# A change to a kernel

A Trainium2 kernel in raw Bass. Each change is traced through the code before it is run; then its result is given, and at the end why.

## The inputs

From the reference program:

~~~python
kernel_name = 'mk_flamingo_gated_d4_seqx_r8_ae5a50'
~~~

The reference program's inputs, by name, type and shape:

~~~text
x: float32 [4, 256, 128]
ctx_1024: float32 [4, 256, 128]
mask_BxS2_ff1: float32 [4, 256]
mask_BxS2_ik0: int32 [4, 256]
g_xattn: float32 [4]
g_ffn: float32 [4]
L0_xattn_Wq: float32 [128, 128]
L0_xattn_bq: float32 [128]
L0_xattn_Wk: float32 [128, 128]
L0_xattn_bk: float32 [128]
L0_xattn_Wv: float32 [128, 128]
L0_xattn_bv: float32 [128]
L0_xattn_Er: float32 [256, 8]
L0_ffn_Wr: float32 [128, 8]
L0_ffn_br: float32 [8]
L0_ffn_W1: float32 [8, 128, 512]
L0_ffn_b1: float32 [8, 512]
L0_ffn_W2: float32 [8, 128, 512]
L0_ffn_b2: float32 [8, 512]
L0_ffn_W3: float32 [8, 512, 128]
L0_ffn_b3: float32 [8, 128]
L1_xattn_Wq: float32 [128, 128]
L1_xattn_bq: float32 [128]
L1_xattn_Wk: float32 [128, 128]
L1_xattn_bk: float32 [128]
L1_xattn_Wv: float32 [128, 128]
L1_xattn_bv: float32 [128]
L1_ffn_clip_x: float32 [1]
L1_ffn_clip_down: float32 [1]
L1_ffn_w_gate: float32 [352, 128]
L1_ffn_w_up: float32 [352, 128]
L1_ffn_w_down: float32 [128, 352]
L2_xattn_WQ: float32 [128, 128]
L2_xattn_WK: float32 [128, 128]
L2_xattn_WV: float32 [128, 128]
L2_xattn_WO: float32 [128, 128]
L2_ffn_W1: float32 [8, 128, 256]
L2_ffn_b1: float32 [8, 256]
L2_ffn_W2: float32 [8, 256, 128]
L2_ffn_b2: float32 [8, 128]
L2_ffn_Wg: float32 [128, 8]
L2_ffn_bg: float32 [8]
L3_xattn_gamma_x: float32 [128]
L3_xattn_beta_x: float32 [128]
L3_xattn_gamma_l: float32 [128]
L3_xattn_beta_l: float32 [128]
L3_xattn_Wq: float32 [128, 512]
L3_xattn_Wkv: float32 [128, 1024]
L3_xattn_Wo: float32 [512, 128]
L3_ffn_gate_w: float32 [128, 8]
L3_ffn_Wu: float32 [8, 128, 32]
L3_ffn_Wv: float32 [8, 128, 32]
L3_ffn_Wo: float32 [8, 32, 128]
~~~

## The kernel

This version passes the check below. Parts that the changes do not touch are left out, as marked.

~~~python
from contextlib import ExitStack
import concourse.bass as bass
import numpy as np
from concourse import mybir
F32 = mybir.dt.float32
BF16 = mybir.dt.bfloat16
F32R = mybir.dt.float32r
U32 = mybir.dt.uint32
I32 = mybir.dt.int32
ALU = mybir.AluOpType
ACT = mybir.ActivationFunctionType
AX = mybir.AxisListType
RMAX = bass.bass_isa.ReduceOp.max
P = 128
NB, S, D = 4, 256, 128
NT = NB * S // P
TOK = NB * S
# ... lines 18 to 20 left out
E = 8
NH3, DH3 = 8, 64
CI, NI = 88, 4
# ... lines 24 to 30 stand in the diff
NB8 = 16 * NH3 * (DH3 + 1) + WIDE - (DH3 + 1)
BIG = 1e30
ROUND = 1.5 * 2.0 ** 23
# ... lines 34 to 36 left out
SLICE8 = float(DH) ** -0.5
# ... lines 38 to 42 left out
UNITS = {0: UNITS8, 1: UNITS1, 2: UNITS8, 3: UNITS3}
# ... lines 44 to 48 left out
def _tile3(i, behind):
    return LAST[3].index(i - WEIGH - behind) if i - WEIGH - behind in LAST[3] else None
def _plan_misc():
    m = []
    def add(name, n, who):
        m.extend((f"{name}.{i}", who) for i in range(n))
    add("k0", 2, "A"); add("ln0", 2, "A"); add("q0", 2, "A"); add("v0", 2, "V")
    add("k2", 2, "A"); add("qer", STAGE, "A")
# ... lines 57 to 67 stand in the diff
    for c in range(4):
        for n in range(2):
            m.append((f"kl.{c}.{n}", "A")); m.append((f"q3.{c}.{n}", "A"))
    for t in range(NT):
        m.append((f"vl.{t}", "AV"[t % 2]))
    for i in range(N3 + WEIGH + 13):
        m.extend((f"{name}.{_tile3(i, behind)}", who) for behind, name, who in STEPS3 if _tile3(i, behind) is not None)
# ... lines 75 to 78 left out
def build(nc, I, out):
    with ExitStack() as ctx:
        def sb(name, shape, dt=F32):
            return ctx.enter_context(nc.sbuf_tensor(name, shape, dt))
        def sem(name):
            return ctx.enter_context(nc.semaphore(name))
# ... lines 85 to 90 left out
        xnT = sb("xnT", [P, TOK])
# ... lines 92 to 100 left out
        cwB = arenaA[:, 0:8192].rearrange("p (e t) -> p e t", e=E)
# ... lines 102 to 104 left out
        wh = place("wh", at_b, [P, 2, 1536])
        wl = place("wl", at_b + 4 * 3072, [P, 2, 1536])
        hh = place("hh", at_b + 4 * 6144, [P, 2, 512])
        hl = place("hl", at_b + 4 * 7168, [P, 2, 512])
# ... lines 109 to 115 left out
        ring = sb("ring", [P, 2, 1536])
# ... lines 117 to 132 left out
        Sx = sb("Sx", [P, 2, 512])
        PR = sb("PR", [P, 2, 512])
        PT = sb("PT", [P, 2, 512])
        sg = sb("sg", [P, 2, 512])
# ... lines 137 to 144 left out
        cwT = sb("cwT", [E, TOK])
# ... lines 146 to 159 left out
        veps = sb("veps", [P, NT])
        rstd = sb("rstd", [P, NT])
# ... lines 162 to 167 stand in the diff
        rw = sb("rw", [P, 4, NT])
        oh = sb("oh", [P, 2, NT, E])
        cw = sb("cw", [P, NT, E])
# ... lines 171 to 176 left out
        def arrives(name, tile, group):
            group = group or name
            if group not in group_sem:
                group_sem[group] = sem("ld_" + group)
# ... lines 181 to 185 left out
        ident = load("ident", [P, P]); maskf = load("maskf", [P, S]); iota = load("iota", [P, E])
# ... lines 187 to 200 left out
        gb1 = load("gb1", [P, E, 2], group="experts2"); gb2 = load("gb2", [E, D], group="experts2")
# ... lines 202 to 211 left out
        ps = ctx.enter_context(nc.psum_tensor("ps", [P, 8, 512], F32))
        SC = [ps[:, 0, :], ps[:, 1, :]]
        TP = [ps[:, 2, :], ps[:, 3, :]]
        OB = [ps[:, 4, :], ps[:, 5, :]]
        MB = [ps[:, 6, :], ps[:, 7, :]]
# ... lines 217 to 220 left out
        ld_x, ld_ctx, ld_ctxT, ld_er, ld_mrow = (sem("ld_" + n) for n in ("x", "ctx", "ctxT", "er", "mrow"))
        stats_ready, moments_ready, variance_ready = sem("stats_ready"), sem("moments_ready"), sem("variance_ready")
        rstd_ready, rows_normed, x_updated = sem("rstd_ready"), sem("rows_normed"), sem("x_updated")
        misc_ready, misc_emptied_v, misc_emptied_a = sem("misc_ready"), sem("misc_emptied_v"), sem("misc_emptied_a")
        v_step, g_step = sem("v_step"), sem("g_step")
        nbq_ready, gates_ready = sem("nbq_ready"), sem("gates_ready")
        sig_exp, pool_consts = sem("sig_exp"), sem("pool_consts")
        kparts_ready, qparts_ready, erparts_ready = sem("kparts_ready"), sem("qparts_ready"), sem("erparts_ready")
        keys_rounded, keys_left, es_loaded = sem("keys_rounded"), sem("keys_left"), sem("es_loaded")
        kp_stored, qp_stored, ks_loaded, qs_loaded = ([sem(f"{n}{f}") for f in range(2)] for n in
                                                      ("kp_stored", "qp_stored", "ks_loaded", "qs_loaded"))
        rel_stored = [sem(f"rel_stored{i}") for i in range(STAGE)]
        rel_loaded = [sem(f"rel_loaded{i}") for i in range(SKEW)]
        rel_masked = sem("rel_masked")
        scores_ready, min_ready, probs_ready = sem("scores_ready"), sem("min_ready"), sem("probs_ready")
        probsT_ready, pv_done, out_read = sem("probsT_ready"), sem("pv_done"), sem("out_read")
        probsT_copied = {"V": sem("probsT_copied_v"), "A": sem("probsT_copied_a")}
        weights_scaled = sem("weights_scaled")
        xmax_ready, xmax_all, xq_ready = sem("xmax_ready"), sem("xmax_all"), sem("xq_ready")
        hmax_ready, hmax_all = sem("hmax_ready"), sem("hmax_all")
        hscale_ready, hscaled, hclipped = sem("hscale_ready"), sem("hscaled"), sem("hclipped")
# ... lines 242 to 249 stand in the diff
        heads_ready, pair_hi, pair_lo = sem("heads_ready"), sem("pair_hi"), sem("pair_lo")
        silu3, s3_ready, out_stored = sem("silu3"), sem("s3_ready"), sem("out_stored")
        block = ctx.enter_context(nc.Block())
        def loaded(eng, *names):
            for n in names:
                eng.wait_ge(loads[n][1], 16 * group_size[loads[n][2]])
        def emptied(eng, name):
            i = AT[name]
            eng.wait_ge(misc_emptied_v if MISC[i][1] == "V" else misc_emptied_a, EMPTIED[i])
        def filled(eng, name):
            eng.wait_ge(misc_ready, AT[name] + 1)
            return MB[AT[name] % 2]
        def copied(eng, u):
            eng.wait_ge(probsT_copied[COPIER[u]], sum(c == COPIER[u] for c in COPIER[:u + 1]))
        def store_parts(eng, parts_ready, parts, store, stored, n, f):
            for a in range(NPART):
                if parts_ready is qparts_ready:
                    eng.wait_ge(qparts_ready, NPART * (2 * n + f) + a + 1)
                elif a == 0:
                    eng.wait_ge(kparts_ready, 2 * n + f + 1)
                eng.dma_start(store[n, f, a].rearrange("d h t -> h d t"),
                             parts[:, a, 512 * f:512 * f + 512]).then_inc(stored[f], 16)
        def stack_keys(eng, n, f):
            eng.wait_ge(kp_stored[f], 16 * NPART * (n + 1))
            src = bass.AP(kpd.tensor, kpd[n, f].offset, [[0, NPART], [NH * 512, NPART * DH], [1, NH * 512]])
            eng.dma_start(KS[:, f].rearrange("p h t -> p (h t)"), src).then_inc(ks_loaded[f], 16)
        def hidden2(j):
            k = j % 2
# ... lines 278 to 285 stand in the diff
                    (qh3[:, s, :], ql3[:, s, :], QT3[:, c, t * P:(t + 1) * P]))
        def bc(ap, n):
            return ap.unsqueeze(2).to_broadcast([ap.shape[0], ap.shape[1], n])
        @block.sync
        def _(sp):
# ... lines 291 to 307 left out
            def experts(layer, e):
                m, s = moe[layer], e % 2
                if e >= 2:
                    sp.wait_ge(m["w_lo"], PIECES[layer] * (e - 1))
                if layer == 0:
                    sp.dma_start(ring[:, s, 0:512], I["f1"][e]).then_inc(m[f"raw{s}"], 16)
# ... lines 314 to 324 left out
            def spread_coefficients(i, e):
                if e < E:
                    sp.dma_start(cwB[:, e, :], cwd[i, e].partition_broadcast(P)).then_inc(cw_loaded[e], 16)
# ... lines 328 to 360 left out
            for n in ("br0", "br2"):
# ... lines 362 to 365 left out
            for n in ("wq1", "wq2", "wv2", "wo2", "maski", "wr2", "gb1", "gb2"):
                fetch(n, I[n])
            sp.dma_start(ctxr[:], I["ctx"].rearrange("(t p) d -> p t d", p=P)).then_inc(ld_ctx, 16)
# ... lines 369 to 374 stand in the diff
                experts(0, e)
                if e < 4:
                    sp.wait_ge(scores_ready, N8)
                    stack_keys(sp, 1, e - 2)
            sp.wait_ge(moe[0]["up"], JOBS[0] * E)
# ... lines 380 to 385 left out
            sp.wait_ge(scores_ready, BASE[3])
            for n in ("wq3", "wkv3", "wo3", "wuv", "wf3"):
# ... lines 388 to 394 stand in the diff
                experts(2, e)
            HALF = DH3 // 2
            for c in range(4):
                emptied(sp, f"kc.{c}.1")
# ... lines 399 to 406 left out
        def _(pool):
            nc.gpsimd.memset(ones[:], 1.0).then_inc(pool_consts, 1)
            nc.gpsimd.memset(mhalf[:], -0.5).then_inc(pool_consts, 1)
            nc.gpsimd.memset(V9[:, :, :, DH:DH + 1], 1.0).then_inc(pool_consts, 1)
            nc.gpsimd.memset(v9[:, NT * NH * (DH + 1):], 0.0).then_inc(pool_consts, 1)
# ... lines 412 to 417 stand in the diff
                ins.then_inc(g_step, 1)
                pool.wait_ge(g_step, count[0])
            def rsqrt(n):
                for f in range(2):
                    s = slice(4 * f, 4 * f + 4)
                    pool.wait_ge(variance_ready, 2 * n + f + 1)
                    nc.gpsimd.tensor_tensor(rstd[:, s], veps[:, s], mhalf[:, s], ALU.pow).then_inc(rstd_ready, 1)
            def split_keys(name, k, parts, i):
# ... lines 426 to 428 left out
                nc.gpsimd.tensor_tensor(k[:, s], k[:, s], parts[:, 0, s], ALU.subtract).then_inc(keys_left, 1)
                pool.wait_ge(keys_rounded, (3, 4, 7, 8)[i])
                nc.gpsimd.tensor_tensor(parts[:, 2, s], k[:, s], parts[:, 1, s], ALU.subtract).then_inc(kparts_ready, 1)
            pool.wait_ge(pool_consts, 2)
# ... lines 433 to 437 left out
            for r in range(N8):
                w = UNITS8[r][3]
                pool.wait_ge(rel_loaded[r % SKEW], 16 * (r // SKEW + 1))
# ... lines 441 to 468 stand in the diff
            nc.gpsimd.partition_all_reduce(amxg, amx, P, RMAX).then_inc(xmax_all, 1)
            pool.wait_ge(hmax_ready, 1)
            nc.gpsimd.partition_all_reduce(amhg, amh, P, RMAX).then_inc(hmax_all, 1)
            pool.wait_ge(hscale_ready, 1)
            v = h1[0:CI, :, 512:1024]
            nc.gpsimd.tensor_scalar(v, v, ish[0:CI, :], ROUND, ALU.mult, ALU.add).then_inc(hscaled, 1)
# ... lines 475 to 486 stand in the diff
            rsqrt(7)
            rsqrt(8)
# ... lines 489 to 496 left out
            def silu_denominator(t):
                pool.wait_ge(silu3, 4 * t + 1)
                nc.gpsimd.tensor_scalar(sg[:, 1, 0:256], sg[:, 1, 0:256], 1.0, None, ALU.add).then_inc(silu3, 1)
            def expert_rows(t):
# ... lines 501 to 507 left out
                nc.gpsimd.tensor_tensor(Sx[:, 0, 0:256].rearrange("p (e r) -> p e r", e=E),
                                        w.rearrange("p (e r) -> p e r", e=E),
                                        bc(cw[:, t, :], 32), ALU.mult).then_inc(s3_ready, 1)
            def rest_of_pair(g):
                for k, (hi, lo, raw) in enumerate(pair(g)):
                    pool.wait_ge(pair_hi, 2 * g + k + 1)
                    nc.gpsimd.tensor_tensor(lo, raw, hi.bitcast(F32), ALU.subtract).then_inc(pair_lo, 1)
# ... lines 515 to 522 left out
        def _(act):
            def take(name, dst, func=ACT.Copy, **kw):
                bank = filled(act, name)
                nc.scalar.activation(dst, bank, func, **kw).then_inc(misc_emptied_a, 1)
# ... lines 527 to 535 left out
            def exps(layer, i):
                _, _, g, w = UNITS[layer][i]
# ... lines 538 to 542 left out
                for k in range(g):
                    ins = nc.scalar.activation(PR[:, u % 2, k * w:(k + 1) * w], src[:, k * w:(k + 1) * w], ACT.Exp,
                                               bias=smin[:, u % 2, k:k + 1], scale=-1.0)
# ... lines 546 to 558 left out
            def finished_tile(i):
# ... lines 560 to 577 left out
                if t is not None:
# ... lines 579 to 581 left out
                    nc.scalar.activation(Sx[:, 1, 0:256], bank[:, 0:256], ACT.Copy).then_inc(misc_emptied_a, 1)
# ... lines 583 to 594 left out
            def round_piece(layer, e, k):
                m, s, a = moe[layer], e % 2, PIECE * k
                if k == 0:
                    act.wait_ge(m[f"raw{s}"], (48 if layer == 0 else 32) * (e // 2 + 1))
                    if e >= 2:
                        act.wait_ge(m["up" if layer == 0 else "gate"], JOBS[layer] * (e - 1))
                if e >= 2 and a >= (1024 if layer == 0 else 256):
                    act.wait_ge(m["down"], JOBS[layer] * (e - 1))
                nc.scalar.activation(wh[:, s, a:a + PIECE], ring[:, s, a:a + PIECE], ACT.Copy).then_inc(m["w_hi"], 1)
            def next_piece(layer, j):
                e, k = j // JOBS[layer], j % JOBS[layer]
                if e + 1 < E and k in PIECE_AT[layer]:
                    round_piece(layer, e + 1, PIECE_AT[layer].index(k))
# ... lines 608 to 616 stand in the diff
                    if j < E * 8:
                        e, c = j // 8, j // 2 % 4
                        act.wait_ge(m["gate"], j + 1)
                        if j >= 2:
                            act.wait_ge(m["mixed"], j - 1)
# ... lines 622 to 660 stand in the diff
                nc.scalar.activation(parts[:, 0, s], bank, ACT.Identity, **kw).then_inc(keys_rounded, 1)
                nc.scalar.activation(k[:, s], bank, ACT.Identity, **kw).then_inc(misc_emptied_a, 1)
# ... lines 663 to 666 left out
            act.wait_ge(pool_consts, 7)
# ... lines 668 to 677 left out
            nc.scalar.activation(sg2, clips[:], ACT.Exp, scale=-1.0).then_inc(sig_exp, 1)
# ... lines 679 to 685 left out
            halves("k1", k1f, ACT.Identity, bias=b1[:, 1:2])
            for r in range(STAGE, LEAD):
                rel(r)
            attention(0)
            for k in range(PIECES[0]):
# ... lines 691 to 700 stand in the diff
                    ins = nc.scalar.activation(V9[:, 4 * n + k, :, 0:DH],
                                               bank[:, 128 * k:128 * k + 128].rearrange("p (h e) -> p h e", h=NH),
                                               ACT.Copy)
                ins.then_inc(misc_emptied_a, 1)
            load_table(ACT.Exp)
            halves("ln2", xnT)
            act.wait_ge(nbq_ready, 2)
            halves("q1", qf, ACT.Identity, bias=nbq1, scale=-SLICE8)
# ... lines 709 to 725 left out
            nc.scalar.activation(h1q[0:CI, :, 0:512], h1[0:CI, :, 0:512], ACT.Identity, bias=minus_round[0:CI, :]) \
                .then_inc(hq_ready0, 1)
            halves("ln4", xnT)
            halves("q2", qf, scale=-SLICE8)
            attention(2)
            halves("oT2", xnT)
            for k in range(PIECES[2]):
# ... lines 733 to 742 stand in the diff
                    nc.scalar.activation(KT3[:, c, 2 * n:2 * n + 2, 0:S], bank.rearrange("p (b t) -> p b t", b=2),
                                         ACT.Copy).then_inc(misc_emptied_a, 1)
            act.wait_ge(vones, 2)
            def values(kind):
                for t in range(0, NT, 1 if kind == "vc" else 2):
                    k = 4 * (t // 2) + 2 * (kind == "vl") + t % 2
                    bank = filled(act, f"{kind}.{t}")
                    nc.scalar.activation(VX[:, k, :, 0:DH3], bank.rearrange("p (h e) -> p h e", h=NH3),
                                         ACT.Copy).then_inc(misc_emptied_a, 1)
            values("vc")
            for c in range(4):
                for n in range(2):
                    bank = filled(act, f"kl.{c}.{n}")
                    nc.scalar.activation(KT3[:, c, 2 * n:2 * n + 2, S:2 * S], bank.rearrange("p (b t) -> p b t", b=2),
                                         ACT.Copy).then_inc(misc_emptied_a, 1)
# ... lines 758 to 765 left out
        def _(dve):
            count = [0]
            def link(ins):
                count[0] += 1
                ins.then_inc(v_step, 1)
                dve.wait_ge(v_step, count[0])
# ... lines 772 to 820 left out
            def minima(layer, i):
                t, _, g, w = UNITS[layer][i]
# ... lines 823 to 848 left out
                    nc.vector.tensor_copy(PT[:, u % 2, :], TP[u % 2]).then_inc(probsT_copied["V"], 1)
# ... lines 850 to 901 left out
            def finished_tile(i):
# ... lines 903 to 925 left out
                if t is not None:
# ... lines 927 to 930 left out
                    nc.vector.tensor_tensor(rw[:, 0, t:t + 1], lmx[:, t, 1:2], lmx[:, t, 0:1], ALU.subtract) \
                        .then_inc(router_in, 1)
# ... lines 933 to 937 left out
                if t is not None:
                    dve.wait_ge(router_exp, 2 + t + 1)
# ... lines 940 to 946 left out
                if t is not None:
# ... lines 948 to 950 left out
                    link(nc.vector.tensor_copy(sg[:, 1, 256:512], bank[:, 0:256]))
                    nc.vector.tensor_tensor(Sx[:, 1, 256:512], bank[:, 256:512], sg[:, 1, 256:512], ALU.mult) \
                        .then_inc(misc_emptied_v, 1)
                for n in range(2):
                    t = _tile3(i, 8 + n)
                    if t is not None:
# ... lines 957 to 963 stand in the diff
                    .then_inc(misc_emptied_v, 1)
                dve.wait_ge(misc_emptied_v, EMPTIED[AT[name]])
# ... lines 966 to 987 stand in the diff
                    link(nc.vector.tensor_scalar(rw[:, 2, :], rw[:, 1, :], 1.0, None, ALU.add))
                    link(nc.vector.reciprocal(rw[:, 3, :], rw[:, 2, :]))
                    link(nc.vector.tensor_tensor(rw[:, 2, :], rw[:, 3, :], rw[:, 1, :], ALU.mult))
# ... lines 991 to 996 stand in the diff
            def take_coefficients(layer):
# ... lines 998 to 1046 stand in the diff
                    .then_inc(misc_emptied_v, 1)
                emptied(dve, name)
                nc.vector.tensor_copy(veps[:, 0:1], x[:, 4 * n, 0:1]).then_inc(x_updated, 4)
            def add_experts(layer, gate):
                for n in range(2):
                    add_half(f"yT{layer}.{n}", n, gate)
            def quantize_weight(w, scales, inverse, nchunk):
                link(nc.vector.tensor_reduce(scales, w, AX.X, ALU.max, apply_absolute_value=True))
# ... lines 1055 to 1066 left out
            nc.vector.tensor_tensor(erp[:, 2, :], erf[:], erp[:, 1, :], ALU.subtract).then_inc(erparts_ready, 1)
# ... lines 1068 to 1078 left out
            nc.vector.tensor_scalar(diag[:], ident[:], wds, None, ALU.mult).then_inc(weights_scaled, 1)
            loaded(dve, "maskf", "b1")
            nc.vector.tensor_scalar(nbq1, b1[:, 0:1], -SLICE8, None, ALU.mult).then_inc(nbq_ready, 1)
            for name, dst in (("wgT.0", wgT), ("wuT.0", wuT)):
                bank = filled(dve, name)
                nc.vector.tensor_copy(dst[:], bank[:, 0:NI * CI]).then_inc(misc_emptied_v, 1)
            bank = filled(dve, "wdT.0")
            nc.vector.tensor_copy(wdT[:], bank[0:CI, :].rearrange("p (c d) -> p c d", c=NI)).then_inc(misc_emptied_v, 1)
            bank = filled(dve, "wdrow.0")
            nc.vector.tensor_copy(wdrow[:], bank[:, 0:D]).then_inc(misc_emptied_v, 1)
            loaded(dve, "bv1")
            for n in range(2):
                take_rows(f"v1.{n}", VA[:, 4 * n:4 * n + 4, 0:D], bv1[:].unsqueeze(1).to_broadcast([P, 4, D]))
            dve.wait_ge(gates_ready, 1)
            attention(0)
# ... lines 1094 to 1101 stand in the diff
            dve.wait_ge(ld_mrow, 16)
            link(nc.vector.tensor_scalar(closed, closed, -10000.0, 10000.0, ALU.mult, ALU.add))
            attention(1)
# ... lines 1105 to 1109 left out
            nc.vector.tensor_reduce(amx, xn[:], AX.XY, ALU.max, apply_absolute_value=True).then_inc(xmax_ready, 1)
# ... lines 1111 to 1119 left out
            nc.vector.tensor_scalar(xq[:], qf, ROUND, None, ALU.subtract).then_inc(xq_ready, 1)
            for j in range(2 * NI):
# ... lines 1122 to 1124 left out
                nc.vector.scalar_tensor_tensor(h1[0:CI, c, 512 * n:512 * n + 512], TP[j % 2][0:CI, :], fu[:, c:c + 1],
                                               sg[0:CI, j % 2, :], ALU.mult, ALU.mult).then_inc(l1_hidden, 1)
            dve.wait_ge(l1_hidden, 2 * NI)
            dve.wait_ge(pool_consts, 7)
# ... lines 1129 to 1148 left out
            for n in range(2):
# ... lines 1150 to 1153 left out
                rows = x[:, 4 * n:4 * n + 4, :]
                nc.vector.scalar_tensor_tensor(rows, y, fac, rows, ALU.mult, ALU.add).then_inc(x_updated, 4)
# ... lines 1156 to 1162 left out
            for n in range(2):
                bank = filled(dve, f"lnc.{n}")
                nc.vector.tensor_scalar(cnT[:, 512 * n:512 * n + 512], bank, lnp[:, 0:1], lnp[:, 1:2],
                                        ALU.mult, ALU.add).then_inc(misc_emptied_v, 1)
            attention(2)
            for n in range(2):
                add_half(f"wo2.{n}", n, 2)
# ... lines 1170 to 1179 stand in the diff
            dve.wait_ge(rows_normed, 8 * NT)
            norm_rows(8, xn)
            loaded(dve, "cos", "sin")
            for n in range(2):
                bank = filled(dve, f"ln8.{n}")
                nc.vector.tensor_scalar(xnT[:, 512 * n:512 * n + 512], bank, lnp[:, 2:3], lnp[:, 3:4],
                                        ALU.mult, ALU.add).then_inc(misc_emptied_v, 1)
# ... lines 1187 to 1192 left out
            def values(kind):
                for t in range(1, NT, 2):
                    k = 4 * (t // 2) + 3
                    bank = filled(dve, f"{kind}.{t}")
                    nc.vector.tensor_copy(VX[:, k, :, 0:DH3], bank.rearrange("p (h e) -> p h e", h=NH3)) \
                        .then_inc(misc_emptied_v, 1)
# ... lines 1199 to 1203 left out
        def _(pe):
            def room(name):
                i = AT[name]
                if i >= 2:
                    emptied(pe, MISC[i - 2][0])
                return MB[i % 2]
# ... lines 1210 to 1214 left out
            def rows(name, xT, w):
# ... lines 1216 to 1283 left out
            def weigh(layer, i):
# ... lines 1285 to 1293 left out
                for k in range(4):
                    pt = PT[:, u % 2, P * k:P * k + P]
                    if layer in (0, 2):
                        hh, jt, last = (h + k, 0, 0) if g == 4 else (h + k // 2, k % 2, 1)
# ... lines 1298 to 1322 left out
            def finished_tile(i):
# ... lines 1324 to 1344 left out
                if t is not None:
                    bank = room(f"router3.{t}")
                    emptied(pe, f"ln9.{t}")
                    nc.tensor.matmul(bank[:, 0:E], xnT[:, P * t:P * t + P], wr3[:], start=True, stop=True) \
                        .then_inc(misc_ready, 1)
                    bank = room(f"uv.{t}")
                    nc.tensor.matmul(bank, xnT[:, P * t:P * t + P], wuv[:], start=True, stop=True) \
                        .then_inc(misc_ready, 1)
                t = _tile3(i, 11)
                if t is not None:
# ... lines 1355 to 1358 left out
                    ins.then_inc(misc_ready, 1)
                t = _tile3(i, 12)
                if t is not None:
# ... lines 1362 to 1366 left out
                    ins.then_inc(misc_ready, 1)
            def logits(name, w):
                bank = room(name)
                for t in range(NT):
                    ins = nc.tensor.matmul(bank[:, E * t:E * t + E], xnT[:, P * t:P * t + P], w[:],
                                           start=True, stop=True)
                ins.then_inc(misc_ready, 1)
# ... lines 1374 to 1385 stand in the diff
                    ins.then_inc(misc_ready, 1)
            def three(out, w, at, xs_hi, xs_lo, start, stop):
                nc.tensor.matmul(out, wh[:, w, at:at + P], xs_hi, start=start, stop=False)
                nc.tensor.matmul(out, wh[:, w, at:at + P], xs_lo, start=False, stop=False)
                return nc.tensor.matmul(out, wl[:, w, at:at + P], xs_hi, start=False, stop=stop)
            def experts(layer, nch, b):
                m, per = moe[layer], 2 * nch
                nj, down_at = E * per, {0: 1024, 2: 256}[layer]
                pe.wait_ge(m["x_lo"], 1)
                for j in range(nj + 3):
                    if j < nj:
                        e, c, n = j // per, j // 2 % nch, j % 2
                        if j % per == 0:
                            pe.wait_ge(m["w_lo"], PIECES[layer] * e + {0: 4, 2: 1}[layer])
                        x_hi, x_lo = xh[:, 512 * n:512 * n + 512], xl[:, 512 * n:512 * n + 512]
                        if j >= 2:
                            pe.wait_ge(m["act"], j - 1)
                        three(SC[j % 2], e % 2, P * c, x_hi, x_lo, True, True).then_inc(m["gate"], 1)
                        if layer == 0:
# ... lines 1405 to 1429 stand in the diff
                        ins = nc.tensor.transpose(bank[:, P * k:P * k + P], xnT[:, P * t:P * t + P], ident[:])
                    ins.then_inc(misc_ready, 1)
# ... lines 1432 to 1434 left out
            loaded(pe, "ident")
# ... lines 1436 to 1444 left out
            for name, w, k in (("wgT.0", wg, 1), ("wuT.0", wu, 2)):
# ... lines 1446 to 1449 left out
                ins.then_inc(misc_ready, 1)
# ... lines 1451 to 1454 left out
            ins.then_inc(misc_ready, 1)
# ... lines 1456 to 1554 left out
def _constants():
    half = DH3 // 2
# ... lines 1557 to 1562 left out
    return {
        "ident": np.eye(P, dtype=np.float32),
        "maskf": np.concatenate([np.zeros((P, P)), np.where(j <= i, 0.0, BIG)], 1).astype(np.float32),
        "iota": np.tile(np.arange(E, dtype=np.float32), (P, 1)),
# ... lines 1567 to 1612 left out
~~~

## The check

Each version is built for the chip and then run in the instruction-level simulator with its race detector on. The run must end, and the outputs must be finite and agree with the reference within bounds. A version can fail by a data race, a semaphore race, a deadlock, NaN or inf, wrong values, a read of memory that it has not written, or a refusal by the build. The simulator fills memory that was never written with NaN and refuses most reads of bytes that still belong to an earlier tile.

## Change 1, to the kernel above

~~~diff
--- before.py
+++ after.py
@@ -24,7 +24,9 @@
 EPS = 1e-5
 PIECE = 256
 PIECES = {0: 6, 2: 2}
-PIECE_AT = {0: [0, 1, 2, 3, 4, 5], 2: [0, 3]}
+PIECE_AT = {0: [0, 1, 2, 3, 4, 5], 2: [0, 2]}
+COEF_AT = {0: 5, 2: 5}
+TAKE_AT = {0: (12, 14), 2: (9, 10)}
 JOBS = {0: 8, 2: 4}
 TURN, WEIGH = 2, 3
 WIDE = 96
@@ -57,11 +59,11 @@
     add("wgT", 1, "V"); add("wuT", 1, "V"); add("wdT", 1, "V"); add("wdrow", 1, "V")
     add("k1", 2, "A"); add("v1", 2, "V")
     m.extend((f"qer.{r}", "A") for r in range(STAGE, N8))
-    add("ln1", 2, "A"); add("router0", 1, "V"); add("cwB0", 2, "A"); add("cwT0", 2, "V"); add("yT0", 2, "V")
+    add("ln1", 2, "A"); add("router0", 1, "V"); add("cwT0", 2, "V"); add("bias0", 2, "V"); add("yT0", 2, "V")
     add("v2", 2, "A"); add("ln2", 2, "A"); add("q1", 2, "A"); add("mean", 2, "A"); add("ln3", 2, "A")
     add("ln4", 2, "A"); add("q2", 2, "A"); add("lnc", 2, "V")
     add("oT2", 2, "A"); add("wo2", 2, "V")
-    add("ln5", 2, "A"); add("router2", 1, "V"); add("cwB2", 2, "A"); add("cwT2", 2, "V"); add("yT2", 2, "V")
+    add("ln5", 2, "A"); add("router2", 1, "V"); add("cwT2", 2, "V"); add("bias2", 2, "V"); add("yT2", 2, "V")
     m.extend((f"kc.{c}.{n}", "A") for c in range(4) for n in range(2))
     add("vc", NT, "A")
     add("ln8", 2, "V")
@@ -162,6 +164,8 @@
         smin = sb("smin", [P, 2, 4])
         rsum = sb("rsum", [P, NH])
         lg = sb("lg", [P, NT, E])
+        lgx = sb("lgx", [P, NT, E])
+        base = sb("base", [P, NT * E])
         lmx = sb("lmx", [P, NT, 8])
         lix = sb("lix", [P, NT, 8], U32)
         lixf = sb("lixf", [P, NT, 8])
@@ -242,8 +246,8 @@
         hq_ready0, hq_ready1 = sem("hq_ready0"), sem("hq_ready1")
         l1_gate, l1_silu, l1_up, l1_hidden, l1_down = (sem("l1_" + n) for n in ("gate", "silu", "up", "hidden", "down"))
         router_in, router_exp, cw_ready = sem("router_in"), sem("router_exp"), sem("cw_ready")
-        moe = {l: {n: sem(f"moe{l}_{n}") for n in ("gate", "act", "up", "mixed", "scaled", "hi", "lo", "down", "raw0",
-                                                   "raw1", "w_hi", "w_lo", "x_hi", "x_lo", "summed")} for l in (0, 2)}
+        moe = {l: {n: sem(f"moe{l}_{n}") for n in ("gate", "act", "up", "mixed", "hi", "lo", "down", "raw0", "raw1",
+                                                   "w_hi", "w_lo", "x_hi", "x_lo", "weighed", "biased", "summed")} for l in (0, 2)}
         cw_stored, cw_loaded = sem("cw_stored"), [sem(f"cw_loaded{e}") for e in range(E)]
         rope_in, rope_done, vones = sem("rope_in"), sem("rope_done"), sem("vones")
         swapped = [sem(f"swapped{c}") for c in range(4)]
@@ -278,8 +282,14 @@
             if j % 4 < 2:
                 return hh[:, k, :], hl[:, k, :], PT[:, k, :]
             return hh_more[:, k, :], hl_more[:, k, :], PR[:, k, :]
-        def rest_done(eng, j):
-            eng.wait_ge(moe[2]["lo"], j + 1)
+        def expert_taken(layer, j):
+            for n in range(2):
+                e, r = divmod(j - TAKE_AT[layer][n], JOBS[layer])
+                if r == 0 and 0 <= e < E:
+                    return e, n
+            return None
+        def sums(e):
+            return OB if e % 2 == 0 else MB
         def pair(g):
             t, c, s = g // 4, g % 4, g % 2
             return ((kh3[:, s, :], kl3[:, s, :], KT3[:, c, t // 2, :]),
@@ -369,6 +379,7 @@
             for n in ("cos", "sin", "lnp", "wr3"):
                 fetch(n, I[n])
             store_coefficients(0, 0)
+            spread_coefficients(0, 0)
             spread_coefficients(0, 1)
             for e in range(2, E):
                 spread_coefficients(0, e)
@@ -388,7 +399,7 @@
                 fetch(n, I[n])
             experts(2, 2)
             store_coefficients(1, 2)
-            for e in range(1, 4):
+            for e in range(4):
                 spread_coefficients(1, e)
             for e in range(3, E):
                 spread_coefficients(1, e + 1)
@@ -412,6 +423,7 @@
             nc.gpsimd.memset(VA[:, :, D:D + 1], 1.0).then_inc(pool_consts, 1)
             nc.gpsimd.memset(amh, 0.0).then_inc(pool_consts, 1)
             nc.gpsimd.memset(minus_round, -ROUND).then_inc(pool_consts, 1)
+            nc.gpsimd.memset(base[:], float(np.e)).then_inc(pool_consts, 1)
             count = [0]
             def link(ins):
                 count[0] += 1
@@ -441,28 +453,33 @@
                 v = skewed[:, r % SKEW, :].rearrange("p (g w) -> p g w", w=w)[:, :, w - P:w]
                 nc.gpsimd.affine_select(out=v, in_=v, pattern=[[0, 512 // w], [-1, P]], compare_op=ALU.is_ge,
                                         fill=BIG, base=0, channel_multiplier=1).then_inc(rel_masked, 1)
-            def split_piece(e, k):
-                m, s, a = moe[0], e % 2, PIECE * k
-                pool.wait_ge(m["w_hi"], PIECES[0] * e + k + 1)
+            def split_piece(layer, e, k):
+                m, s, a = moe[layer], e % 2, PIECE * k
+                pool.wait_ge(m["w_hi"], PIECES[layer] * e + k + 1)
                 nc.gpsimd.tensor_tensor(wl[:, s, a:a + PIECE], ring[:, s, a:a + PIECE],
                                         wh[:, s, a:a + PIECE].bitcast(F32), ALU.subtract).then_inc(m["w_lo"], 1)
             rsqrt(1)
             for k in range(PIECES[0]):
-                split_piece(0, k)
-            m = moe[0]
-            for j in range(E * 8):
-                e, n = j // 8, j % 2
-                if j < 2:
-                    emptied(pool, f"cwB0.{n}")
-                elif e >= 1 and j % 8 == 0:
-                    pool.wait_ge(cw_loaded[e], 16)
-                pool.wait_ge(m["mixed"], j + 1)
-                if j >= 2:
-                    pool.wait_ge(m["lo"], j - 1)
-                nc.gpsimd.tensor_tensor(PT[:, j % 2, :], PR[:, j % 2, :], cwB[:, e, 512 * n:512 * n + 512],
-                                        ALU.mult).then_inc(m["scaled"], 1)
-                if e + 1 < E and j % 8 in PIECE_AT[0]:
-                    split_piece(e + 1, PIECE_AT[0].index(j % 8))
+                split_piece(0, 0, k)
+            def exponentials(n):
+                pool.wait_ge(router_in, n + 1)
+                v, w = (lgx[:].rearrange("p t e -> p (t e)"), NT * E) if n else (rw[:, 0, :], NT)
+                nc.gpsimd.tensor_tensor(v if n else rw[:, 1, :], base[:, 0:w], v, ALU.pow).then_inc(router_exp, 1)
+            def add_expert(layer, e, n):
+                m, half = moe[layer], xnT[:, 512 * n:512 * n + 512]
+                pool.wait_ge(m["weighed"], 2 * e + n + 1)
+                pool.wait_ge(m["biased"], n + 1)
+                if e >= 1:
+                    pool.wait_ge(m["summed"], 2 * (e - 1) + n + 1)
+                nc.gpsimd.tensor_tensor(half, half, Sx[:, n, :], ALU.add).then_inc(m["summed"], 1)
+            pool.wait_ge(pool_consts, 8)
+            exponentials(0)
+            for e in range(E):
+                if e + 1 < E:
+                    for k in range(PIECES[0]):
+                        split_piece(0, e + 1, k)
+                for n in range(2):
+                    add_expert(0, e, n)
             for n in (2, 3):
                 rsqrt(n)
             pool.wait_ge(xmax_ready, 1)
@@ -475,12 +492,15 @@
             for n in (4, 5, 6):
                 rsqrt(n)
             m = moe[2]
-            for j in range(E * 4):
-                pool.wait_ge(m["hi"], j + 1)
-                if j >= 4:
-                    pool.wait_ge(m["down"], j - 3)
-                hi, lo, rows = hidden2(j)
-                nc.gpsimd.tensor_tensor(lo, rows, hi.bitcast(F32), ALU.subtract).then_inc(m["lo"], 1)
+            for k in range(PIECES[2]):
+                split_piece(2, 0, k)
+            exponentials(1)
+            for e in range(E):
+                if e + 1 < E:
+                    for k in range(PIECES[2]):
+                        split_piece(2, e + 1, k)
+                for n in range(2):
+                    add_expert(2, e, n)
             pool.wait_ge(m["down"], E * 4)
             nc.gpsimd.memset(VX[:, :, :, DH3:DH3 + 1], 1.0).then_inc(vones, 1)
             nc.gpsimd.memset(arenaB[:, 16 * NH3 * (DH3 + 1):], 0.0).then_inc(vones, 1)
@@ -608,9 +628,6 @@
             def round_rows(layer):
                 emptied(act, f"ln{5 if layer else 1}.1")
                 nc.scalar.activation(xh[:], xnT[:], ACT.Copy).then_inc(moe[layer]["x_hi"], 1)
-            def first_coefficients(layer):
-                for n in range(2):
-                    take(f"cwB{layer}.{n}", cwB[:, 0, 512 * n:512 * n + 512])
             def experts0():
                 m = moe[0]
                 for j in range(E * 8 + 1):
@@ -622,39 +639,32 @@
                         nc.scalar.activation(sg[:, j % 2, :], SC[j % 2], ACT.Silu, bias=hb1[:, e, c:c + 1]) \
                             .then_inc(m["act"], 1)
                     if j == 1:
-                        first_coefficients(0)
                         for f in range(2):
                             act.wait_ge(kp_stored[f], 16 * NPART * 2)
                     if j >= 1:
-                        act.wait_ge(m["scaled"], j)
+                        act.wait_ge(m["mixed"], j)
                         if j >= 3:
                             act.wait_ge(m["down"], j - 2)
-                        nc.scalar.activation(hh[:, (j - 1) % 2, :], PT[:, (j - 1) % 2, :], ACT.Copy) \
+                        nc.scalar.activation(hh[:, (j - 1) % 2, :], PR[:, (j - 1) % 2, :], ACT.Copy) \
                             .then_inc(m["hi"], 1)
                     next_piece(0, j)
             def experts2():
                 m = moe[2]
-                for j in range(E * 4):
-                    e, c = j // 4, j // 2 % 2
-                    act.wait_ge(m["gate"], j + 1)
-                    if j >= 2:
-                        act.wait_ge(m["scaled"], j - 1)
-                    nc.scalar.activation(sg[:, j % 2, :], SC[j % 2], ACT.Gelu, bias=gb1[:, e, c:c + 1]) \
-                        .then_inc(m["act"], 1)
-                    if j == 1:
-                        first_coefficients(2)
+                for j in range(E * 4 + 1):
+                    if j < E * 4:
+                        e, c = j // 4, j // 2 % 2
+                        act.wait_ge(m["gate"], j + 1)
+                        if j >= 4:
+                            act.wait_ge(m["lo"], j - 3)
+                        nc.scalar.activation(hidden2(j)[2], SC[j % 2], ACT.Gelu, bias=gb1[:, e, c:c + 1]) \
+                            .then_inc(m["act"], 1)
+                    if j >= 1:
+                        hi, _, rows = hidden2(j - 1)
+                        act.wait_ge(m["act"], j)
+                        if j >= 5:
+                            act.wait_ge(m["down"], j - 4)
+                        nc.scalar.activation(hi, rows, ACT.Copy).then_inc(m["hi"], 1)
                     next_piece(2, j)
-            def take_sums(layer):
-                for n in range(2):
-                    act.wait_ge(moe[layer]["down"], E * (8 if layer == 0 else 4) - 1 + n)
-                    nc.scalar.activation(xnT[:, 512 * n:512 * n + 512], OB[n], ACT.Copy) \
-                        .then_inc(moe[layer]["summed"], 1)
-            def router(n):
-                act.wait_ge(router_in, n + 1)
-                if n == 1:
-                    nc.scalar.activation(lg[:], lg[:], ACT.Exp).then_inc(router_exp, 1)
-                else:
-                    nc.scalar.activation(rw[:, 1, :], rw[:, 0, :], ACT.Exp).then_inc(router_exp, 1)
             def keys(name, k, parts, i, **kw):
                 s = slice(512 * (i % 2), 512 * (i % 2) + 512)
                 bank = filled(act, f"{name}.{i % 2}")
@@ -691,10 +701,8 @@
                 round_piece(0, 0, k)
             halves("ln1", xnT)
             round_rows(0)
-            router(0)
             loaded(act, "hb1")
             experts0()
-            take_sums(0)
             for n in range(2):
                 bank = filled(act, f"v2.{n}")
                 for k in range(4):
@@ -733,10 +741,8 @@
                 round_piece(2, 0, k)
             halves("ln5", xnT)
             round_rows(2)
-            router(1)
             loaded(act, "gb1")
             experts2()
-            take_sums(2)
             for c in range(4):
                 for n in range(2):
                     bank = filled(act, f"kc.{c}.{n}")
@@ -957,7 +963,7 @@
                         dve.wait_ge(silu3, 4 * t + 2 + n)
                         e = sg[:, 1, 128 * n:128 * n + 128]
                         nc.vector.reciprocal(e, e).then_inc(silu3, 1)
-            def router(n, name, bias):
+            def choose_experts(n, name, bias):
                 bank = filled(dve, name)
                 v = bank[:, 0:NT * E].rearrange("p (t e) -> p t e", t=NT)
                 nc.vector.tensor_tensor(lg[:], v, bias[:].unsqueeze(1).to_broadcast([P, NT, E]), ALU.add) \
@@ -966,22 +972,26 @@
                 for t in range(NT):
                     ins = nc.vector.max(lmx[:, t, :], lg[:, t, :])
                 link(ins)
+                if n == 1:
+                    nc.vector.tensor_tensor(lgx[:], lg[:], bc(lmx[:, :, 0], E), ALU.subtract).then_inc(router_in, 1)
+                else:
+                    nc.vector.tensor_tensor(rw[:, 0, :], lmx[:, :, 1], lmx[:, :, 0], ALU.subtract) \
+                        .then_inc(router_in, 1)
+            def index_experts(n):
                 for t in range(NT):
                     ins = nc.vector.max_index(lix[:, t, :], lmx[:, t, :], lg[:, t, :])
                 link(ins)
-                if n == 1:
-                    nc.vector.tensor_tensor(lg[:], lg[:], bc(lmx[:, :, 0], E), ALU.subtract).then_inc(router_in, 1)
-                else:
-                    nc.vector.tensor_tensor(rw[:, 0, :], lmx[:, :, 1], lmx[:, :, 0], ALU.subtract) \
-                        .then_inc(router_in, 1)
                 link(nc.vector.tensor_copy(lixf[:], lix[:]))
+            def match_experts(n):
                 iot = iota[:].unsqueeze(1).to_broadcast([P, NT, E])
-                nc.vector.tensor_tensor(oh[:, 0], iot, bc(lixf[:, :, 0], E), ALU.is_equal)
+                ins = nc.vector.tensor_tensor(oh[:, 0], iot, bc(lixf[:, :, 0], E), ALU.is_equal)
                 if n != 1:
-                    nc.vector.tensor_tensor(oh[:, 1], iot, bc(lixf[:, :, 1], E), ALU.is_equal)
+                    ins = nc.vector.tensor_tensor(oh[:, 1], iot, bc(lixf[:, :, 1], E), ALU.is_equal)
+                link(ins)
+            def coefficients(n):
                 dve.wait_ge(router_exp, n + 1)
                 if n == 1:
-                    link(nc.vector.tensor_reduce(rw[:, 2, :], lg[:], AX.X, ALU.add))
+                    link(nc.vector.tensor_reduce(rw[:, 2, :], lgx[:], AX.X, ALU.add))
                     link(nc.vector.reciprocal(rw[:, 3, :], rw[:, 2, :]))
                     nc.vector.tensor_tensor(cw[:], oh[:, 0], bc(rw[:, 3, :], E), ALU.mult).then_inc(cw_ready, 1)
                 else:
@@ -991,6 +1001,20 @@
                     nc.vector.tensor_tensor(oh[:, 0], oh[:, 0], bc(rw[:, 3, :], E), ALU.mult)
                     link(nc.vector.tensor_tensor(oh[:, 1], oh[:, 1], bc(rw[:, 2, :], E), ALU.mult))
                     nc.vector.tensor_tensor(cw[:], oh[:, 0], oh[:, 1], ALU.add).then_inc(cw_ready, 1)
+            def route(layer, name, bias, j):
+                n = layer // 2
+                if j == 0:
+                    choose_experts(n, name, bias)
+                if j == 1:
+                    index_experts(n)
+                if j == 2:
+                    match_experts(n)
+                if j == 3:
+                    coefficients(n)
+                if j == COEF_AT[layer]:
+                    take_coefficients(layer)
+                if j == COEF_AT[layer] + 1:
+                    take_bias(layer)
             def split_rows(layer):
                 dve.wait_ge(moe[layer]["x_hi"], 1)
                 nc.vector.tensor_tensor(xl[:], xnT[:], xh[:].bitcast(F32), ALU.subtract).then_inc(moe[layer]["x_lo"], 1)
@@ -998,49 +1022,56 @@
                 for n in range(2):
                     bank = filled(dve, f"cwT{layer}.{n}")
                     nc.vector.tensor_copy(cwT[:, 512 * n:512 * n + 512], bank[0:E, :]).then_inc(misc_emptied_v, 1)
+            def take_bias(layer):
+                for n in range(2):
+                    bank = filled(dve, f"bias{layer}.{n}")
+                    nc.vector.tensor_copy(xnT[:, 512 * n:512 * n + 512], bank).then_inc(misc_emptied_v, 1)
+                    emptied(dve, f"bias{layer}.{n}")
+                    nc.vector.tensor_copy(rsum[:, n:n + 1], xnT[:, 512 * n:512 * n + 1]).then_inc(moe[layer]["biased"], 1)
+            def weigh_expert(layer, j):
+                taken = expert_taken(layer, j)
+                if taken is None:
+                    return
+                (e, n), m = taken, moe[layer]
+                dve.wait_ge(m["down"], JOBS[layer] * (e + 1) - 1 + n)
+                if n == 0:
+                    dve.wait_ge(cw_loaded[e], 16 * (1 + layer // 2))
+                if e >= 1:
+                    dve.wait_ge(m["summed"], 2 * (e - 1) + n + 1)
+                nc.vector.tensor_tensor(Sx[:, n, :], sums(e)[n], cwB[:, e, 512 * n:512 * n + 512], ALU.mult) \
+                    .then_inc(m["weighed"], 1)
             def experts0():
                 m = moe[0]
-                for j in range(E * 8 + 1):
+                for j in range(E * 8 + 7):
                     if j < E * 8:
                         e, c = j // 8, j // 2 % 4
                         dve.wait_ge(m["act"], j + 1)
                         dve.wait_ge(m["up"], j + 1)
                         if j >= 2:
-                            dve.wait_ge(m["scaled"], j - 1)
+                            dve.wait_ge(m["hi"], j - 1)
+                            dve.wait_ge(m["lo"], j - 1)
                         nc.vector.scalar_tensor_tensor(PR[:, j % 2, :], TP[j % 2], hb2[:, e, c:c + 1], sg[:, j % 2, :],
                                                        ALU.add, ALU.mult).then_inc(m["mixed"], 1)
-                    if j >= 1:
+                    if 1 <= j <= E * 8:
                         dve.wait_ge(m["hi"], j)
                         if j >= 3:
                             dve.wait_ge(m["down"], j - 2)
                         k = (j - 1) % 2
-                        nc.vector.tensor_tensor(hl[:, k, :], PT[:, k, :], hh[:, k, :].bitcast(F32), ALU.subtract) \
+                        nc.vector.tensor_tensor(hl[:, k, :], PR[:, k, :], hh[:, k, :].bitcast(F32), ALU.subtract) \
                             .then_inc(m["lo"], 1)
-            def split_piece(e, k):
-                m, s, a = moe[2], e % 2, PIECE * k
-                dve.wait_ge(m["w_hi"], PIECES[2] * e + k + 1)
-                nc.vector.tensor_tensor(wl[:, s, a:a + PIECE], ring[:, s, a:a + PIECE],
-                                        wh[:, s, a:a + PIECE].bitcast(F32), ALU.subtract).then_inc(m["w_lo"], 1)
+                    route(0, "router0.0", br0, j)
+                    weigh_expert(0, j)
             def experts2():
                 m = moe[2]
-                for j in range(E * 4):
-                    e, n = j // 4, j % 2
-                    if j < 2:
-                        emptied(dve, f"cwB2.{n}")
-                    elif e >= 1 and j % 4 == 0:
-                        dve.wait_ge(cw_loaded[e], 32)
-                    dve.wait_ge(m["act"], j + 1)
-                    hi, lo, rows = hidden2(j)
-                    if j >= 4:
-                        rest_done(dve, j - 4)
-                    nc.vector.tensor_tensor(rows, sg[:, j % 2, :], cwB[:, e, 512 * n:512 * n + 512],
-                                            ALU.mult).then_inc(m["scaled"], 1)
-                    if e + 1 < E and j % 4 in PIECE_AT[2]:
-                        split_piece(e + 1, PIECE_AT[2].index(j % 4))
-                    dve.wait_ge(m["scaled"], j + 1)
-                    if j >= 4:
-                        dve.wait_ge(m["down"], j - 3)
-                    nc.vector.tensor_copy(hi, rows).then_inc(m["hi"], 1)
+                for j in range(E * 4 + 7):
+                    if 1 <= j <= E * 4:
+                        hi, lo, rows = hidden2(j - 1)
+                        dve.wait_ge(m["hi"], j)
+                        if j >= 5:
+                            dve.wait_ge(m["down"], j - 4)
+                        nc.vector.tensor_tensor(lo, rows, hi.bitcast(F32), ALU.subtract).then_inc(m["lo"], 1)
+                    route(2, "router2.0", br2, j)
+                    weigh_expert(2, j)
             def add_half(name, n, gate):
                 rows = x[:, 4 * n:4 * n + 4, :].rearrange("p t d -> p (t d)")
                 nc.vector.scalar_tensor_tensor(rows, filled(dve, name), tg[:, gate:gate + 1], rows, ALU.mult, ALU.add) \
@@ -1094,8 +1125,6 @@
             norm_rows(1, x, 1)
             loaded(dve, "br0", "iota", "hb2")
             split_rows(0)
-            router(0, "router0.0", br0)
-            take_coefficients(0)
             experts0()
             add_experts(0, 4)
             norm_rows(2, x, 2)
@@ -1170,10 +1199,6 @@
             norm_rows(6, x, 5)
             loaded(dve, "br2")
             split_rows(2)
-            for k in range(PIECES[2]):
-                split_piece(0, k)
-            router(1, "router2.0", br2)
-            take_coefficients(2)
             experts2()
             add_experts(2, 6)
             norm_rows(7, x, 6)
@@ -1374,12 +1399,6 @@
             def turn_coefficients(layer, n_cw):
                 pe.wait_ge(cw_ready, n_cw)
                 for n in range(2):
-                    bank = room(f"cwB{layer}.{n}")
-                    for k in range(4):
-                        ins = nc.tensor.matmul(bank[:, P * k:P * k + P], cw[:, 4 * n + k, 0:1].to_broadcast([P, P]),
-                                               ident[:], start=True, stop=True)
-                    ins.then_inc(misc_ready, 1)
-                for n in range(2):
                     bank = room(f"cwT{layer}.{n}")
                     for k in range(4):
                         ins = nc.tensor.transpose(bank[0:E, P * k:P * k + P], cw[:, 4 * n + k, :], ident[:])
@@ -1405,25 +1424,29 @@
                             if j >= 2:
                                 pe.wait_ge(m["mixed"], j - 1)
                             three(TP[j % 2], e % 2, 512 + P * c, x_hi, x_lo, True, True).then_inc(m["up"], 1)
-                    if j == 1:
+                    if j == COEF_AT[layer]:
                         turn_coefficients(layer, 1 + layer // 2)
-                    if j == 8:
+                    if j == COEF_AT[layer] + 1:
                         emptied(pe, f"cwT{layer}.1")
                         for n in range(2):
-                            nc.tensor.matmul(OB[n], b[:], cwT[:, 512 * n:512 * n + 512], start=False, stop=False)
+                            bank = room(f"bias{layer}.{n}")
+                            nc.tensor.matmul(bank, b[:], cwT[:, 512 * n:512 * n + 512], start=True, stop=True) \
+                                .then_inc(misc_ready, 1)
                     if j >= 3:
                         i = j - 3
                         e, c, n = i // per, i // 2 % nch, i % 2
                         if i % per == 0:
                             pe.wait_ge(m["w_lo"], PIECES[layer] * (e + 1))
-                        if layer == 0:
-                            pe.wait_ge(m["lo"], i + 1)
-                        else:
-                            rest_done(pe, i)
+                        pe.wait_ge(m["lo"], i + 1)
+                        if i % per < 2 and e >= 2:
+                            pe.wait_ge(m["weighed"], 2 * (e - 2) + n + 1)
+                        if i % per == 0 and e == 1:
+                            emptied(pe, f"bias{layer}.1")
                         hi, lo = hidden2(i)[:2] if layer == 2 else (hh[:, i % 2, :], hl[:, i % 2, :])
-                        three(OB[n], e % 2, down_at + P * c, hi, lo, i < 2, i >= nj - 2).then_inc(m["down"], 1)
-                for n in range(2):
-                    pe.wait_ge(m["summed"], n + 1)
+                        three(sums(e)[n], e % 2, down_at + P * c, hi, lo, i % per < 2, i % per >= per - 2) \
+                            .then_inc(m["down"], 1)
+                for n in range(2):
+                    pe.wait_ge(m["summed"], 2 * (E - 1) + n + 1)
                     bank = room(f"yT{layer}.{n}")
                     for k in range(4):
                         t = 4 * n + k
~~~

### Trace

1. The diff, hunk by hunk.
- Constants: `PIECE_AT[2]` becomes `[0, 2]`; `COEF_AT` and `TAKE_AT` are new.
- Misc plan: `cwB0`/`cwB2` leave, `bias0`/`bias2` (2 each, "V") come in after `cwT`.
- SBUF: `lgx` [P, 8, 8] and `base` [P, 64] are new, 512 bytes per partition together.
- Semaphores: `scaled` goes; `weighed` and `biased` are new; `summed` changes meaning.
- Helpers: `rest_done` goes; `expert_taken` and `sums` (OB for even experts, MB for odd) are new.
- Sync queue: `cwB` row 0 is loaded for both layers.
- Pool: `base` memset; `split_piece` for both layers; `exponentials` by `pow`; `add_expert` into `xnT`.
- ACT: `first_coefficients`, `take_sums` and `router` go; hi rounding reads `PR` in layer 0 and `hidden2` rows in layer 2.
- DVE: the router is cut into stages; `take_bias` and `weigh_expert` are new; both experts loops are rewritten.
- PE: bias matmuls go to the misc banks; down sums alternate OB/MB; the `yT` wait uses the new `summed` count.

2. `lgx`, `base`, `Sx`. `base[:]` is memset as the eighth `pool_consts` increment, and Pool executes `pool.wait_ge(pool_consts, 8)` before the first `pow` that reads `base`. `lgx` is written in `choose_experts(1)`, with `router_in` to 2; `exponentials(1)` waits `router_in >= 2`. `Sx[:, n, :]` is written by DVE under `weighed` and read by Pool after `2 * e + n + 1`. All Pool operands are SBUF, which matters because the Trainium skill's PSUM page says GpSimd cannot touch PSUM. These accesses close.

3. Does `take_bias` overwrite `xnT` too early? Readers are ACT's `round_rows` (`x_hi`, awaited by `split_rows`), DVE's own `split_rows`, and the PE logits. The `bias` bank is filled on PE after router and cwT, so `filled(dve, "bias0.n")` follows the logits. The add then waits `biased >= n + 1`, raised after `emptied(dve, ...)`. Closed.

4. Layer 0 progress, `JOBS` 8, `TAKE_AT` (12, 14). DVE j=3 raises `cw_ready`; PE turns at j=5; DVE takes cwT at j=5 and bias at j=6. PE at j=6 needs `emptied cwT0.1`, met after DVE j=5. Down i=8 (j=11) awaits `emptied bias0.1`, met after DVE j=6. Weighing (0,0) at j=12 needs `down >= 7`, and (0,1) at j=14 needs 8; i=7 is issued at PE j=10. PE i=16 (j=19) needs `weighed >= 1`, met at DVE j=12.

5. Does the Pool order fit layer 0? Pool runs split(0), `exponentials(0)`, split(1), add(0,0), add(0,1), split(2). PE j=16 needs `w_lo >= 6*2+4 = 16`, which is piece 3 of expert 2, so it sits behind add(0,1), which needs `weighed >= 2` from DVE j=14. DVE j=14 needs `act` 15, `up` 15, `hi` 14 and `down` 12. `act` and `up` come from PE j=14; down i=11 comes from PE j=14 as well. All precede j=16, so the order has a margin of one iteration: 14 < 16.

6. Layer 0 end: does `yT0.0` write a bank still being read? Items before `yT0.0` are 10 + STAGE + 4 + 4 + (N8 − STAGE) + 2 + 1 + 2 + 2 = 23 + N8. `UNITS8` is left out; if N8 is even, `yT0.0` lies in MB[1]. PE then waits only `summed >= 15` and `emptied bias0.0`, while DVE's weighing of (7,1) at j=70 reads MB[1]. The wait for 15 reaches back only to (7,0). That pair would be unordered, but it depends on a hidden parity, and the Pool add between them makes overlap in time unlikely. It stays a possible race.

7. Layer 2, the same question with `JOBS` 4 and `TAKE_AT` (9, 10). Pool runs `split_piece(2, 0, k)` for k = 0, 1 (`w_lo` to 2), `exponentials(1)`, then e=0: split of expert 1 (`w_lo` to 4), `add_expert(2, 0, 0)`, `add_expert(2, 0, 1)`; only at e=1 does it split expert 2 (`w_lo` 5 and 6). DVE's old `split_piece` is removed, so Pool is the only source of `w_lo` here.

8. When can `add_expert(2, 0, 0)` run? It waits `m["weighed"] >= 1`. `expert_taken(2, j)` with n=0 gives e=0, r=0 at j = 9; n=1 gives it at j = 10. So DVE must reach the end of iteration 9, then iteration 10, before Pool leaves e=0.

9. What does DVE j=9 need? First, `dve.wait_ge(m["hi"], 9)`, then `down >= 5`. `hi` 9 is issued in ACT's iteration j=9. That iteration first executes `act.wait_ge(m["gate"], j + 1)`, i.e. `gate >= 10`. Even without this line, `hi` 9 rounds the rows of job 8, which need `gate` 9.

10. What does PE need for gate 9? At j=8, `j % per == 0` with per = 2·2 = 4 and e = 2: `pe.wait_ge(m["w_lo"], PIECES[layer] * e + 1)` = 2·2+1 = 5. After j=7 `w_lo` is 4. The fifth increment is split(2, 2, 0) on Pool, behind both adds of expert 0.

11. Cycle: PE j=8 awaits `w_lo` 5; Pool awaits `weighed` 1; DVE j=9 awaits `hi` 9; ACT awaits `gate` 10 (at ACT j=8, `gate` 9 already fails); PE never issues it. Could another path free an edge? Down jobs i ≤ 4 are issued by PE j=7, giving `down` 5, but that does not touch any of these four waits. ACT rounding expert 2's pieces raises only `w_hi`. No edge depends on timing. The finding is a hang in the third expert of layer 2 on every schedule.

12. Remaining places, briefly. `hidden2` slots in layer 2: ACT overwrites rows after `lo >= j - 3`, and hi after `down`. `rsum[:, n:n+1]` is only a sink here, outside attention. PE reuse of OB at e=2 is held by `weighed >= 2*(e-2)+n+1`.

13. Weighing: the layer 0 `yT0.0` bank is an ordering gap that hangs on the unseen N8. The layer 2 cycle rests only on printed lines and holds for any speed of the engines. Expected: the run reaches layer 2 and stops there with PE, ACT, DVE and Pool all waiting.

Verdict before the run: it deadlocks (chance of passing: 3 in 100).

### Result

The version failed with a data race.

~~~text
PsumBankConflict: PSUM bank conflict (core 0): PE WRITE(ps) and the earlier DVE READ(ps) both use PSUM bank 7, partitions 0-31, and nothing orders them: the earlier instruction is DVE instruction #611 and engine PE is only synchronized with DVE instructions through #610.
Prior Instruction I-4497 : DVE TensorTensor wait:S[moe0_summed]>=14 out=[dt.float32@Sx_set+512:[[1024, 128], [1, 512]]] in=[dt.float32@ps_set+3584:[[4096, 128], [1, 512]], dt.float32@arenaA_set+7680:[[16384, 128], [1, 512]]] op=AluOpType.mult  update:S[moe0_weighed]++1
Current Instruction I-8147 :  PE Matmult wait:S[misc_emptied_v]>=12 out=[dt.float32@ps_set+3584:[[4096, 128], [1, 128]]] in=[dt.float32@in_ident_set:[[128, 128], [1, 128]], dt.float32@xnT_set:[[1024, 128], [1, 128]]] start_tensor_calc=True stop_tensor_calc=True is_transpose=True tile_size=(128, 128) tile_position=(0, 0) 
~~~

## Trying a fix

Step 6 names it: DVE #611 reads bank 7 (`Sx_set+512`, expert 7, n=1), and PE's transpose for `yT0.0` follows only #610. PE must await `weighed` 16 before either output bank, in both layers. Steps 7 to 11 name a second fault: Pool needs split expert 2 before adding expert 0.

~~~diff
--- before.py
+++ after.py
@@ -496,8 +496,10 @@
                 split_piece(2, 0, k)
             exponentials(1)
+            for k in range(PIECES[2]):
+                split_piece(2, 1, k)
             for e in range(E):
-                if e + 1 < E:
+                if e + 2 < E:
                     for k in range(PIECES[2]):
-                        split_piece(2, e + 1, k)
+                        split_piece(2, e + 2, k)
                 for n in range(2):
                     add_expert(2, e, n)
@@ -1446,4 +1448,5 @@
                         three(sums(e)[n], e % 2, down_at + P * c, hi, lo, i % per < 2, i % per >= per - 2) \
                             .then_inc(m["down"], 1)
+                pe.wait_ge(m["weighed"], 2 * E)
                 for n in range(2):
                     pe.wait_ge(m["summed"], 2 * (E - 1) + n + 1)
~~~

Only DVE raises `weighed`, so 16 orders both last bank reads before `yT`. In layer 2, splits for expert e follow the adds of e-3, whose second weighing is at DVE j=4e-2, before PE j=4e needs them. `w_hi` still protects each reused `wl` slot. No space is added. The remaining risk is an unseen arena overlap or a layer 2 ordering fault that the stop hid. Chance of passing: 80 in 100.

The patched version passed the check.

The run confirms that both hunks together pass; the patched version was not run on a chip. It cures the reported fault. Neither hunk was tested alone, so the need for the first, Pool's, rests on the printed lines, not on a run. "before either output bank, in both layers" asks too much: 29 tiles lie from `yT0.0` to `yT2.0`, so the parity flips and `summed` 15 and 16 already cover layer 2. There the added wait holds `yT2.0` behind the weighing of (7,1), an order that it does not need.

## Why change 1 failed

A PSUM bank's next writer must follow that bank's last reader, and Pool's `summed` 15 reaches DVE only up to the weighing of (7,0), not that of (7,1). Before the change the sums stayed in `OB`, which misc tiles never use. Where the two accesses meet on a chip, the Trainium skill's page "PSUM — Partial Sum Buffer" says they raise `PSUM_COLLISION` and mostly give wrong reads. Whether they overlap in time on a chip was not measured.

The trace in hindsight. Step 6 found the very pair, then set it aside because overlap was "unlikely" and `N8` unseen. The checker asks for an order, not for overlap. The Pool add that PE awaits is that of (7,0), so it does not stand between the read of (7,1) and the write and orders nothing between them. Its total is also wrong: 10 + 4 + 4 + 2 + 1 + 2 + 2 is 25, so `yT0.0` has index 25 + `N8`. The parity is unchanged, and the message settles it as MB[1].

Step 13 ranked badly. Layer 0 ends before layer 2 starts, so the race is met first.

The cycle of steps 7 to 11 stands on the printed lines, but the stop in layer 0 hid it and no run showed it. In the patched version `split_piece(2, e + 2, k)` comes ahead of `add_expert(2, e, n)`, so that cycle is gone.

To carry over. When accumulators move into PSUM banks that a rotating tile plan also uses, match each later write of a bank to its last reader by bank parity, and, when predicting which fault is reported first, rank an unordered pair in an earlier layer above a deadlock in a later one.
